# A change to a kernel

A Trainium2 kernel in raw Bass. Each change is traced through the code before it is run; then its result is given, and at the end why.

## The inputs

From the reference program:

~~~python
kernel_name = 'mk_adj_resnorm_d2_adj_r2_4a912c'
~~~

The reference program's inputs, by name, type and shape:

~~~text
x: float32 [5120, 64]
adj: float32 [5120, 5120]
L0_gnn_W_u: float32 [64, 64]
L0_gnn_diag_u: float32 [2048]
L0_gnn_par_u: float32 [2]
L0_gnn_W_i: float32 [64, 64]
L0_gnn_diag_i: float32 [3072]
L0_gnn_par_i: float32 [2]
L0_gnn_ln_gamma: float32 [64]
L0_gnn_ln_beta: float32 [64]
L1_gnn_t: float32 [1]
L1_gnn_B: float32 [64, 64]
L1_gnn_W1: float32 [65, 128]
L1_gnn_b1: float32 [128]
L1_gnn_W2: float32 [128, 64]
L1_gnn_b2: float32 [64]
~~~

## The kernel

This version passes the check below. Parts that the changes do not touch are left out, as marked.

~~~python
from contextlib import ExitStack
import concourse.bass as bass
from concourse import mybir
F32 = mybir.dt.float32
F32R = mybir.dt.float32r
ALU = mybir.AluOpType
ACT = mybir.ActivationFunctionType
AX = mybir.AxisListType
P = 128
D = 64
N = 5120
T = N // P
H = 128
USERS = 2048
LN_EPS = 1e-5
W = 256
NB = N // W
CH = W // P
G = 4
NG = T // G
RAW = 5
U = G // 2
NU = T // U
NAT = 5
DOUBLE = 3
P2_AFTER = {2: [0], 3: [1], 4: [2], 5: [3], **{2 * g - 1: [g] for g in range(4, NG)}}
ADD_AFTER = {5: [0], 6: [1], 7: [2], 8: [3], 10: [4], 12: [5], 14: [6], 16: [7], 18: [8], 19: [9]}
# ... lines 28 to 44 stand in the diff
        def sb(name, shape, dt=F32, scope=ctx):
            return scope.enter_context(nc.sbuf_tensor(name, shape, dt))
        def sem(name):
            return ctx.enter_context(nc.semaphore(name))
        ps = ctx.enter_context(nc.psum_tensor("ps", [P, 8, 512], F32))
        ident = sb("ident", [P, P])
        ident_r = sb("ident_r", [P, P], F32R)
        X = sb("X", [P, T, D])
        stat = sb("stat", [P, T, 2 * D], F32R)
        hT = sb("hT", [P, N])
        diag = sb("diag", [P, T])
        wu = sb("wu", [D, D])
        wi = sb("wi", [D, D])
        pars = sb("pars", [P, 4])
        pp = sb("pp", [P, 2])
        gam = sb("gam", [P, D])
        bet = sb("bet", [P, D])
        b2r = sb("b2r", [P, D])
        BTs = sb("BTs", [D, D])
        w1 = sb("w1", [D, H])
        w1t = sb("w1t", [P, 1])
        b1c = sb("b1c", [P, 1])
# ... lines 67 to 83 stand in the diff
            xsT = sb("xsT", [D, 2, BT * P], scope=before)
            ef = sb("ef", [P, 2, BT * D], scope=before)
        with ExitStack() as second:
# ... lines 87 to 108 stand in the diff
        raw_in = [sem(f"raw_in{s}") for s in range(RAW)]
        id_zero, id_made, id_round = sem("id_zero"), sem("id_made"), sem("id_round")
        pp_made, hb_made = sem("pp_made"), sem("hb_made")
        xs_made, xs_turned, xsT_copied, e_mm, e_made = (sem(n) for n in ("xs_made", "xs_turned", "xsT_copied", "e_mm", "e_made"))
        e_sum, e_hi = sem("e_sum"), sem("e_hi")
        x_doubled, base_made = sem("x_doubled"), sem("base_made")
        hT_zeroed = sem("hT_zeroed")
        hi_ready = sem("hi_ready")
# ... lines 117 to 133 stand in the diff
        out_v = out.rearrange("(t p) d -> p t d", p=P)
        x_v = x.rearrange("(t p) d -> p t d", p=P)
# ... lines 136 to 142 stand in the diff
            return g + NG * (J % 2)
        block = ctx.enter_context(nc.Block())
        @block.sync
        def _(sp):
            sp.dma_start(X[:, :, :], x_v).then_inc(x_in, 16)
            def load_block(J, peeled):
                first_col = J * W if peeled else sp.snap(J * W)
                for g in range(NG):
                    s = g % RAW
                    if not peeled or g >= RAW:
                        done = G // U * (NG * J + g - RAW + 1)
                        sp.wait_ge(lo_dve, done)
                        sp.wait_ge(lo_pool, done)
                    sp.dma_start(raw[:, s, :, :], adj_cols[:, g, :, bass.ds(first_col, W)]).then_inc(raw_in[s], 16)
            load_block(0, True)
            with sp.Fori(1, NB) as J:
                load_block(J, False)
            def load_piece(m, c):
                sp.dma_start(raw2[:, c, :, :], adj_cols[:, m, :, c * PW:(c + 1) * PW]).then_inc(raw2_in[c], 16)
            def store(m):
# ... lines 163 to 178 stand in the diff
                load_group(m)
                store(m - 2)
            store(NG - 2)
            store(NG - 1)
            sp.wait_ge(stored, 16 * NG)
        @block.scalar
        def _(act):
            with nc.allow_non_contiguous_dma("small constants, once"):
                for dst, src in (
                    (diag[:, 0:UT], diag_u.rearrange("(t p) -> p t", p=P)),
                    (diag[:, UT:T], diag_i.rearrange("(t p) -> p t", p=P)),
                    (wu[:, :], W_u), (wi[:, :], W_i),
                    (pars[:, 0:2], par_u.partition_broadcast(P)),
                    (pars[:, 2:4], par_i.partition_broadcast(P)),
                    (gam[:, :], ln_gamma.partition_broadcast(P)),
                    (bet[:, :], ln_beta.partition_broadcast(P)),
                    (b2r[:, :], b2.partition_broadcast(P)),
                    (BTs[:, :], B.rearrange("o d -> d o")),
                    (w1[:, :], W1[0:D, :]),
# ... lines 198 to 200 left out
                    (w2[:, :], W2),
                ):
                    act.dma_start(dst, src).then_inc(consts_in, 16)
            for b in range(NBATCH):
# ... lines 205 to 207 left out
                act.copy(xsT[:, b % 2, :], ps[0:D, BANK_T + 2:BANK_T + 4, :].rearrange("p a c -> p (a c)")).then_inc(xsT_copied, 1)
            def copy_yT(J):
                act.wait_ge(p1_done, NU * J)
                act.copy(yT[:, :], ps[:, BANK_YT, 0:W]).then_inc(yT_copied, 1)
            def keep_tiles(J, peeled):
                for g in range(NG):
                    for half in range(2):
                        u = 2 * (NG * J + g) + half
                        act.wait_ge(t_done, u + 1)
                        if not peeled and half == 0:
                            if g >= DOUBLE:
                                act.wait_ge(p2_done, NG * (J - 1) + g + 1)
                            else:
                                act.wait_ge(y_turned, J)
                        b0 = BANK_T + 2 * half
                        dst = AT[:, slot_of(J, g), :, :, half * 2 * P:(half + 1) * 2 * P]
                        act.copy(dst.rearrange("p h k (r i) -> p r (h k) i", r=2),
                                 ps[:, b0:b0 + 2, :].rearrange("p r (q i) -> p r q i", i=P)).then_inc(at_ready, 1)
            keep_tiles(0, True)
            with act.Fori(1, NB) as J:
# ... lines 228 to 249 stand in the diff
                    act.wait_ge(t2_done, v + 1)
# ... lines 251 to 267 stand in the diff
                split_hi(m, False)
            copy_acc(NG)
        @block.gpsimd
        def _(pool):
            pool.memset(ident[:, :], 0.0).then_inc(id_zero, 1)
# ... lines 273 to 278 stand in the diff
                half = u % 2
                pool.wait_ge(hi_ready, NU * J + u + 1)
                pool.tensor_tensor(nat_lo[:, u % NAT, 1, :], raw[:, u // 2 % RAW, half * U + 1, :],
                                   nat_hi[:, u % NAT, 1, :].bitcast(F32), ALU.subtract).then_inc(lo_pool, 1)
            pool.wait_ge(consts_in, 16 * CONSTS)
            for u in range(NU):
                split_lo(0, u)
                if u % (NU // NBATCH) == NU // NBATCH - 1:
                    b = u // (NU // NBATCH)
                    xb = X[:, b * BT:(b + 1) * BT, :]
                    pool.wait_ge(e_made, NBATCH)
                    pool.tensor_tensor(xb, xb, xb, ALU.add).then_inc(x_doubled, 1)
                    pool.wait_ge(x_doubled, b + 1)
                    pool.tensor_tensor(xb, xb, bet[:, :].unsqueeze(1).to_broadcast([P, BT, D]), ALU.add).then_inc(base_made, 1)
# ... lines 293 to 316 stand in the diff
            def fold(m, peeled):
                for c in range(PIECES):
                    if not peeled and c == PIECES - 1:
                        rstd_of_out(m - 1)
                    n = PIECES * m + c
# ... lines 322 to 340 stand in the diff
            rstd_of_out(NG - 1)
        @block.vector
        def _(dve):
            dve.wait_ge(id_made, 1)
            dve.tensor_copy(ident_r[:, :], ident[:, :]).then_inc(id_round, 1)
# ... lines 346 to 351 stand in the diff
                    dve.wait_ge(xs_turned, b - 1)
                dve.tensor_tensor(xs[:, b % 2, :, :], X[:, b * BT:(b + 1) * BT, :],
                                  diag[:, b * BT:(b + 1) * BT].unsqueeze(2).to_broadcast([P, BT, D]),
                                  ALU.mult).then_inc(xs_made, 1)
            def make_e(b):
                who = 0 if b * BT < UT else 1
                dve.wait_ge(e_mm, b + 1)
                if b == 0:
                    dve.wait_ge(pp_made, 1)
                e = ef[:, b % 2, :]
                dve.scalar_tensor_tensor(e, ps[:, BANK_P2 + b % 2, :], pp[:, who:who + 1],
                                         X[:, b * BT:(b + 1) * BT, :].rearrange("p t d -> p (t d)"),
                                         ALU.mult, ALU.add).then_inc(e_sum, 1)
                dve.wait_ge(e_sum, b + 1)
                dst = stat[:, b * BT:(b + 1) * BT, :]
                ev = e.rearrange("p (t d) -> p t d", d=D)
                dve.tensor_copy(dst[:, :, 0:D], ev).then_inc(e_hi, 1)
                dve.wait_ge(e_hi, b + 1)
                dve.tensor_tensor(dst[:, :, D:2 * D], ev, dst[:, :, 0:D].bitcast(F32), ALU.subtract).then_inc(e_made, 1)
            scale_x(0)
            scale_x(1)
            for b in range(NBATCH):
                make_e(b)
                if b + 2 < NBATCH:
                    scale_x(b + 2)
            def split(J, u, peeled):
                n = NU * J + u
                g, half = u // 2, u % 2
                s = g % RAW
                if half == 0:
                    dve.wait_ge(raw_in[s], 16 * (NG // RAW * J + g // RAW + 1))
                if not peeled or u >= NAT:
                    dve.wait_ge(p1_done, n - NAT + 1)
                dve.tensor_copy(nat_hi[:, u % NAT, :, :], raw[:, s, half * U:(half + 1) * U, :]).then_inc(hi_ready, 1)
                dve.wait_ge(hi_ready, n + 1)
                dve.tensor_tensor(nat_lo[:, u % NAT, 0, :], raw[:, s, half * U, :], nat_hi[:, u % NAT, 0, :].bitcast(F32),
# ... lines 388 to 402 stand in the diff
                dve.tensor_tensor(cols, cols, ps[:, BANK_P2 + g % 2, :], ALU.add).then_inc(h_added, 1)
            for u in range(NU):
                split(0, u, True)
            dve.wait_ge(hT_zeroed, 1)
            with dve.Fori(1, NB) as J:
                for u in range(NU):
                    split(J, u, False)
                    if u == MAKE_Y_AFTER:
                        make_y(J)
# ... lines 412 to 510 stand in the diff
                                                   ost[:, 2, :].unsqueeze(2).to_broadcast(wide), ALU.mult, ALU.mult)
                ins.then_inc(epi_link, 1)
            def split_lo(m, peeled):
                for k in range(T):
                    v = T * m + k
                    dve.wait_ge(hi2_ready, v + 1)
                    dve.tensor_tensor(s_lo[:, k % STAGE, :], ps[:, BANK_T + k % TB, :],
                                      s_hi[:, k % STAGE, :].bitcast(F32), ALU.subtract).then_inc(lo2_ready, 1)
                    if not peeled and 4 <= k and (k - 4) % 2 == 0 and (k - 4) // 2 < EPI:
                        epilogue(m - 1, (k - 4) // 2)
# ... lines 521 to 527 stand in the diff
            for s in range(EPI):
                epilogue(NG - 1, s)
        @block.tensor
        def _(pe):
            pe.wait_ge(id_made, 1)
            pe.wait_ge(consts_in, 16 * CONSTS)
            def turn_xs(b):
                pe.wait_ge(xs_made, b + 1)
                if b:
                    pe.wait_ge(xsT_copied, b)
                for r in range(BT):
                    ins = pe.transpose(ps[0:D, BANK_T + 2 + r // 4, (r % 4) * P:(r % 4 + 1) * P], xs[:, b % 2, r, :], ident[:, :])
                ins.then_inc(xs_turned, 1)
            def mm_e(b):
# ... lines 542 to 544 left out
                w = wu if b * BT < UT else wi
                for r in range(BT):
                    ins = pe.matmul(ps[:, BANK_P2 + b % 2, r * D:(r + 1) * D], xsT[:, b % 2, r * P:(r + 1) * P], w[:, :],
# ... lines 548 to 550 left out
            for b in range(NBATCH):
                if b + 1 < NBATCH:
                    turn_xs(b + 1)
                mm_e(b)
            def turn_tiles(J, u, peeled):
                n = NU * J + u
                pe.wait_ge(lo_dve, n + 1)
                pe.wait_ge(lo_pool, n + 1)
                if not peeled or u >= 2:
                    pe.wait_ge(at_ready, n - 1)
                for r in range(U):
                    for h, part in enumerate((nat_hi, nat_lo)):
                        for k in range(CH):
                            q = h * CH + k
                            ins = pe.transpose(ps[:, BANK_T + u % 2 * U + r, q * P:(q + 1) * P].bitcast(F32R),
                                               part[:, u % NAT, r, k * P:(k + 1) * P], ident_r[:, :])
                ins.then_inc(t_done, 1)
            def mm_y(u):
                for r in range(U):
                    i = u * U + r
                    for part in (nat_hi, nat_lo):
                        ins = pe.matmul(ps[:, BANK_YT, 0:W], stat[:, i, :], part[:, u % NAT, r, :],
                                        start=(i == 0 and part is nat_hi), stop=(i == T - 1 and part is nat_lo))
                ins.then_inc(p1_done, 1)
# ... lines 575 to 581 stand in the diff
                    pe.wait_ge(y_ready, J)
                pe.wait_ge(at_ready, 2 * (NG * (J - 1) + g + 1))
                if g >= 2:
                    pe.wait_ge(h_added, NG * (J - 1) + g - 1)
                for k in range(CH):
                    for h in range(2):
                        ins = pe.matmul(ps[:, BANK_P2 + g % 2, :], ystat[:, k, :], AT[:, slot_of(J - 1, g), h, k, :],
                                        start=(k == 0 and h == 0), stop=(k == CH - 1 and h == 1))
                ins.then_inc(p2_done, 1)
            def block_products(J, peeled):
                turn_tiles(J, 0, peeled)
                for u in range(NU):
                    if u == 0 and not peeled:
                        turn_tiles(J, 1, peeled)
                        turn_y(J)
                    elif u != 1 and u or peeled and u:
                        turn_tiles(J, u, peeled)
                    mm_y(u)
                    if not peeled:
# ... lines 601 to 652 stand in the diff
                    pe.wait_ge(raw2_in[k // KP], 16 * (m + 1))
                if not peeled or k >= TB:
                    pe.wait_ge(lo2_ready, v - TB + 1)
                for r in range(G):
                    ins = pe.transpose(ps[:, BANK_T + k % TB, r * P:(r + 1) * P],
                                       raw2[:, k // KP, r, (k % KP) * P:(k % KP + 1) * P], ident[:, :])
                ins.then_inc(t2_done, 1)
            def mm_az(m, k, peeled):
                pe.wait_ge(lo2_ready, T * m + k + 1)
                if k == 0 and not peeled:
                    pe.wait_ge(acc_copied, m)
                ins = pe.matmul(ps[:, BANK_ACC, :], stat[:, k, :], s_hi[:, k % STAGE, :], start=(k == 0), stop=False)
                if k % KP == KP - 1:
                    ins.then_inc(turned, 1)
                pe.matmul(ps[:, BANK_ACC, :], stat[:, k, :], s_lo[:, k % STAGE, :], start=False,
                          stop=(k == T - 1)).then_inc(p3_done, 1)
# ... lines 669 to 675 stand in the diff
                    if k < T:
                        turn_chunk(m, k, peeled)
                    if k >= LAG:
# ... lines 679 to 685 stand in the diff
            turn_out(NG)
_INS = ["x", "adj", "L0_gnn_W_u", "L0_gnn_diag_u", "L0_gnn_par_u", "L0_gnn_W_i", "L0_gnn_diag_i", "L0_gnn_par_i",
        "L0_gnn_ln_gamma", "L0_gnn_ln_beta", "L1_gnn_t", "L1_gnn_B", "L1_gnn_W1", "L1_gnn_b1", "L1_gnn_W2", "L1_gnn_b2"]
def kernel(**inputs):
    import numpy as _np
    import concourse.bacc as _bacc
    from concourse import mybir as _mybir
    from concourse.bass_utils import run_bass_kernel_spmd as _run
    nc = _bacc.Bacc("TRN2", target_bir_lowering=False, num_devices=1)
    arrays, args = {}, []
    for name in _INS:
# ... lines 697 to 703 left out
~~~

## The check

Each version is built for the chip and then run in the instruction-level simulator with its race detector on. The run must end, and the outputs must be finite and agree with the reference within bounds. A version can fail by a data race, a semaphore race, a deadlock, NaN or inf, wrong values, a read of memory that it has not written, or a refusal by the build. The simulator fills memory that was never written with NaN and refuses most reads of bytes that still belong to an earlier tile. The race detector takes semaphore waits and drains, with what follows from them, as order. Queue order serves between TensorE's matmuls and transposes, except in the row-tile case below; on another engine it does not order a compute instruction's write after an earlier compute instruction's read, whatever the distance. It also counts as data races, when nothing orders them, two engines on one PSUM bank and 32-partition quadrant, reads included; two matmuls from different row tiles of one tiling mode into one bank and quadrant; and two Pool instructions in which different Q7 cores both read or both write the same 16 partitions, the cores being counted from each operand's start partition. A wait on an engine's compute instruction covers its earlier compute instructions. Most reads of SBUF or PSUM bytes last written under another tensor's name are refused, padding included.

## Change 1, to the kernel above

~~~diff
--- before.py
+++ after.py
@@ -28,17 +28,19 @@
 MAKE_Y_AFTER = 3
 BT = 8
 NBATCH = T // BT
+ROUNDS = NG + 3
 PIECES = 4
 PW = N // PIECES
 KP = PW // P
-STAGE = 4
+STAGE = 5
 TB = 4
-LAG = 2
-FOLD_ROWS = 2
+LAG = 3
 BANK_YT, BANK_Y = 0, 1
 BANK_T = 2
 BANK_P2 = 6
 BANK_ACC, BANK_OUT = 0, 1
+BANK_H = 2
+BANK_X1T, BANK_HID, BANK_Z, BANK_U = 4, 5, 0, 1
 def build(nc, x, adj, W_u, diag_u, par_u, W_i, diag_i, par_i, ln_gamma, ln_beta, t, B, W1, b1, W2, b2, out):
     ctx = ExitStack()
     with ctx:
@@ -67,17 +69,17 @@
         tc = sb("tc", [P, 1])
         hbias = sb("hbias", [P, 1])
         w2 = sb("w2", [H, D])
-        minus_half = sb("minus_half", [P, BT])
-        hid = sb("hid", [P, BT * P])
-        accT = hid[:, 0:G * P]
-        dump = hT[:, 0:2 * PW].rearrange("p (a c) -> p a c", a=2)
+        minus_half = sb("minus_half", [P, G])
+        add_halves = sb("add_halves", [P, D])
+        centre = sb("centre", [P, 2, D])
+        hid = sb("hid", [P, G * P])
+        accT = sb("accT", [P, G * P])
         with ExitStack() as first:
             AT = sb("AT", [P, NG + DOUBLE, 2, CH, G * P], F32R, first)
             raw = sb("raw", [P, RAW, G, W], scope=first)
             nat_hi = sb("nat_hi", [P, NAT, U, W], F32R, first)
             nat_lo = sb("nat_lo", [P, NAT, U, W], F32R, first)
             yT = sb("yT", [P, W], scope=first)
-            yf = sb("yf", [P, CH, D], scope=first)
             ystat = sb("ystat", [P, CH, 2 * D], F32R, first)
         with ExitStack() as before:
             xs = sb("xs", [P, 2, BT, D], scope=before)
@@ -87,22 +89,20 @@
             raw2 = sb("raw2", [P, PIECES, G, PW], scope=second)
             s_hi = sb("s_hi", [P, STAGE, G * P], F32R, second)
             s_lo = sb("s_lo", [P, STAGE, G * P], F32R, second)
-            f1 = sb("f1", [P, FOLD_ROWS, PW // 2], scope=second)
-            f2 = sb("f2", [P, FOLD_ROWS, PW // 4], scope=second)
-            f3 = sb("f3", [P, FOLD_ROWS, PW // 8], scope=second)
             Z = sb("Z", [P, T, D], scope=second)
             R = sb("R", [P, T, D], scope=second)
-            hc = sb("hc", [P, 2, BT, D], scope=second)
-            sq = sb("sq", [P, BT, D], scope=second)
-            st = sb("st", [P, 5, BT], scope=second)
-            x1 = sb("x1", [P, 2, BT, D], scope=second)
-            x1b = sb("x1b", [P, BT, D], scope=second)
-            xT = sb("xT", [D, BT * P], scope=second)
+            a = sb("a", [P, 2, G, D], scope=second)
+            sq1 = sb("sq1", [P, G, D + 1], scope=second)
+            sq2 = sb("sq2", [P, G, D + 1], scope=second)
+            st = sb("st", [P, 2, 5, G], scope=second)
+            x1 = sb("x1", [P, 2, G, D], scope=second)
+            xT = sb("xT", [D, G * P], scope=second)
+            f1 = sb("f1", [P, G, PW // 2], scope=second)
             rsp = sb("rsp", [P, T, PIECES], scope=second)
             rst = sb("rst", [P, G], scope=second)
             o = sb("o", [P, G, D], scope=second)
             oz = sb("oz", [P, G, D], scope=second)
-            osq = sb("osq", [P, G, D], scope=second)
+            osq = sb("osq", [P, G, D + 1], scope=second)
             ost = sb("ost", [P, 3, G], scope=second)
         consts_in = sem("consts_in")
         x_in = sem("x_in")
@@ -117,17 +117,19 @@
         lo_dve, lo_pool = sem("lo_dve"), sem("lo_pool")
         t_done, at_ready = sem("t_done"), sem("at_ready")
         p1_done, yT_copied, y_turned = sem("p1_done"), sem("yT_copied"), sem("y_turned")
-        y_sum, y_hi, y_ready = sem("y_sum"), sem("y_hi"), sem("y_ready")
+        y_hi, y_ready = sem("y_hi"), sem("y_ready")
         p2_done, h_added = sem("p2_done"), sem("h_added")
-        h_turned, ln_link, hn_read, x1_ready = sem("h_turned"), sem("ln_link"), sem("hn_read"), sem("x1_ready")
-        var_ready, rstd_ready, orstd_ready, var_eps, half_made = (
-            sem(n) for n in ("var_ready", "rstd_ready", "orstd_ready", "var_eps", "half_made"))
+        add_made, centre_made, eps_set = sem("add_made"), sem("centre_made"), sem("eps_set")
+        h_centred, sq1_made, sum1_ready, rstd1_ready, h_scaled = (
+            sem(n) for n in ("h_centred", "sq1_made", "sum1_ready", "rstd1_ready", "h_scaled"))
+        a_ready, a_summed, a_centred, sq2_made, sum2_ready, rstd2_ready, x1_ready = (
+            sem(n) for n in ("a_ready", "a_summed", "a_centred", "sq2_made", "sum2_ready", "rstd2_ready", "x1_ready"))
+        half_made, orstd_ready = sem("half_made"), sem("orstd_ready")
         x1_turned, xT_copied, z_mm, hid_mm, hid_made, u_mm = (sem(n) for n in ("x1_turned", "xT_copied", "z_mm", "hid_mm", "hid_made", "u_mm"))
         x1b_made, z_copied, z_hi, z_ready, r_ready = (sem(n) for n in ("x1b_made", "z_copied", "z_hi", "z_ready", "r_ready"))
         raw2_in = [sem(f"raw2_in{c}") for c in range(PIECES)]
         t2_done, hi2_ready, lo2_ready, p3_done = sem("t2_done"), sem("hi2_ready"), sem("lo2_ready"), sem("p3_done")
         turned, fold1, fold2, fold3, fold_summed = (sem(n) for n in ("turned", "fold1", "fold2", "fold3", "fold_summed"))
-        act_summed = [sem(f"act_summed{r}") for r in range(FOLD_ROWS, G)]
         acc_copied, o_turned, epi_link = sem("acc_copied"), sem("o_turned"), sem("epi_link")
         stored = sem("stored")
         adj_cols = adj.rearrange("(g r p) c -> p g r c", r=G, p=P)
@@ -136,7 +138,7 @@
         UT = USERS // P
         CONSTS = 15
         RSTD_SCALE = float(D) ** 0.5
-        EPI = 11
+        EPI = 9
         def slot_of(J, g):
             if g >= DOUBLE:
                 return g
@@ -163,16 +165,18 @@
                 first_tile = sp.snap(m * G) if not isinstance(m, int) else m * G
                 sp.wait_ge(epi_link, EPI * (m + 1))
                 sp.dma_start(out_v[:, bass.ds(first_tile, G), :], R[:, bass.ds(first_tile, G), :]).then_inc(stored, 16)
-            sp.wait_ge(p2_done, NB * NG)
             for c in range(PIECES):
+                last = -(-(c + 1) * G * PW // (2 * CH * G * P)) - 1
+                if last < DOUBLE:
+                    sp.wait_ge(p2_done, NG * (NB - 2) + last + 1)
+                else:
+                    sp.wait_ge(p2_done, NG * (NB - 1) + last + 1)
                 load_piece(0, c)
             def load_group(m):
                 for c in range(PIECES):
                     n = PIECES * (m - 1) + c
                     sp.wait_ge(turned, n + 1)
                     sp.wait_ge(fold1, n + 1)
-                    for summed in act_summed:
-                        sp.wait_ge(summed, n + 1)
                     load_piece(m, c)
             load_group(1)
             with sp.Fori(2, NG) as m:
@@ -228,22 +232,46 @@
                 copy_yT(J)
                 keep_tiles(J, False)
             copy_yT(NB)
-            for b in range(NBATCH):
-                act.wait_ge(x1_turned, b + 1)
-                if b >= 1:
-                    act.wait_ge(z_mm, b)
-                    act.wait_ge(hid_mm, b)
-                act.copy(xT[:, :], ps[0:D, BANK_T + 2:BANK_T + 4, :].rearrange("p a c -> p (a c)")).then_inc(xT_copied, 1)
-                act.wait_ge(hid_mm, b + 1)
-                if b == 0:
-                    act.wait_ge(hb_made, 1)
-                if b >= 1:
-                    act.wait_ge(u_mm, b)
-                act.activation(hid[:, :], ps[:, BANK_T + 2:BANK_T + 4, :].rearrange("p a c -> p (a c)"), ACT.Tanh,
-                               bias=hbias[:, 0:1]).then_inc(hid_made, 1)
+            for i in range(ROUNDS):
+                if 2 <= i < NG + 2:
+                    g = i - 2
+                    act.wait_ge(x1_turned, g + 1)
+                    if g >= 1:
+                        act.wait_ge(z_mm, g)
+                        act.wait_ge(hid_mm, g)
+                    act.copy(xT[:, :], ps[0:D, BANK_X1T, :]).then_inc(xT_copied, 1)
+                if 1 <= i < NG + 1:
+                    g = i - 1
+                    act.wait_ge(a_centred, g + 1)
+                    if g >= 1:
+                        act.wait_ge(sum2_ready, g)
+                    if g == 0:
+                        act.wait_ge(eps_set, 3)
+                    act.square(sq2[:, :, 0:D], a[:, g % 2, :, :]).then_inc(sq2_made, 1)
+                if i < NG:
+                    act.wait_ge(h_centred, i + 1)
+                    if i >= 1:
+                        act.wait_ge(sum1_ready, i)
+                    if i == 0:
+                        act.wait_ge(eps_set, 3)
+                    hv = ps[:, BANK_H + i % 2, :].rearrange("p (t w d) -> p t w d", w=2, d=D)
+                    act.square(sq1[:, :, 0:D], hv[:, :, 0, :]).then_inc(sq1_made, 1)
+                if 2 <= i < NG + 2:
+                    g = i - 2
+                    tiles = slice(g * G, (g + 1) * G)
+                    zv = ps[:, BANK_Z, 0:G * D].rearrange("p (t d) -> p t d", d=D)
+                    act.wait_ge(z_mm, g + 1)
+                    act.copy(stat[:, tiles, 0:D], zv).then_inc(z_hi, 1)
+                    act.copy(Z[:, tiles, :], zv).then_inc(z_copied, 1)
+                    act.wait_ge(hid_mm, g + 1)
+                    if g == 0:
+                        act.wait_ge(hb_made, 1)
+                    else:
+                        act.wait_ge(u_mm, g)
+                    act.activation(hid[:, :], ps[:, BANK_HID, :], ACT.Tanh, bias=hbias[:, 0:1]).then_inc(hid_made, 1)
             def copy_acc(m):
                 act.wait_ge(p3_done, T * m)
-                act.copy(accT, ps[:, BANK_ACC, :]).then_inc(acc_copied, 1)
+                act.copy(accT[:, :], ps[:, BANK_ACC, :]).then_inc(acc_copied, 1)
             def split_hi(m, peeled):
                 for k in range(T):
                     v = T * m + k
@@ -251,17 +279,6 @@
                     if not peeled or k >= STAGE:
                         act.wait_ge(p3_done, v - STAGE + 1)
                     act.copy(s_hi[:, k % STAGE, :], ps[:, BANK_T + k % TB, :]).then_inc(hi2_ready, 1)
-                    c = k // KP
-                    if k % KP in (3, 7):
-                        q = (k % KP - 3) // 4
-                        r = FOLD_ROWS + q
-                        if q == 0:
-                            act.wait_ge(raw2_in[c], 16 * (m + 1))
-                        if not peeled or c:
-                            act.wait_ge(act_summed[q], PIECES * m + c)
-                        act.activation(dump[:, q, :], raw2[:, c, r, :], ACT.Copy,
-                                       accum_out=rsp[:, bass.ds(m * G + r, 1), c]).then_inc(act_summed[q], 1)
-            act.wait_ge(r_ready, NBATCH)
             split_hi(0, True)
             with act.Fori(1, NG) as m:
                 copy_acc(m)
@@ -273,6 +290,8 @@
             pool.wait_ge(id_zero, 1)
             pool.affine_select(out=ident[:, :], in_=ident[:, :], compare_op=ALU.not_equal, fill=1.0, base=0,
                                pattern=[[-1, P]], channel_multiplier=1).then_inc(id_made, 1)
+            pool.wait_ge(id_made, 1)
+            pool.tensor_tensor(add_halves[:, :], ident[:, 0:D], ident[:, D:2 * D], ALU.add).then_inc(add_made, 1)
             pool.memset(minus_half[:, :], -0.5).then_inc(half_made, 1)
             pool.memset(hT[:, :], 0.0).then_inc(hT_zeroed, 1)
             def split_lo(J, u):
@@ -293,24 +312,29 @@
             with pool.Fori(1, NB) as J:
                 for u in range(NU):
                     split_lo(J, u)
-            def rstd(k):
-                pool.wait_ge(var_ready, k + 1)
-                pool.tensor_scalar(st[:, 1 + k % 2, :], st[:, 1 + k % 2, :], LN_EPS * D, None, ALU.add).then_inc(var_eps, 1)
-                pool.wait_ge(var_eps, k + 1)
-                pool.tensor_tensor(st[:, 3 + k % 2, :], st[:, 1 + k % 2, :], minus_half[:, :], ALU.pow).then_inc(rstd_ready, 1)
-            def add_b2(b):
-                pool.wait_ge(x1_ready, b + 1)
-                if b >= 1:
-                    pool.wait_ge(r_ready, b)
-                pool.tensor_tensor(x1b[:, :, :], x1[:, b % 2, :, :], b2r[:, :].unsqueeze(1).to_broadcast([P, BT, D]),
-                                   ALU.add).then_inc(x1b_made, 1)
-            pool.wait_ge(half_made, 1)
-            for b in range(NBATCH):
-                rstd(2 * b)
-                if b:
-                    add_b2(b - 1)
-                rstd(2 * b + 1)
-            add_b2(NBATCH - 1)
+            pool.wait_ge(p1_done, NB * NU)
+            for squares in (sq1, sq2, osq):
+                pool.memset(squares[:, :, D], LN_EPS * D).then_inc(eps_set, 1)
+            def rstd(of, i, ready):
+                pool.tensor_tensor(st[:, i % 2, of + 1, :], st[:, i % 2, of, :], minus_half[:, :], ALU.pow).then_inc(ready, 1)
+            for i in range(NG + 1):
+                if i < NG:
+                    pool.wait_ge(sum1_ready, i + 1)
+                    if i >= 2:
+                        pool.wait_ge(h_scaled, i - 1)
+                    rstd(0, i, rstd1_ready)
+                if i >= 1:
+                    pool.wait_ge(sum2_ready, i)
+                    if i >= 3:
+                        pool.wait_ge(x1_ready, i - 2)
+                    rstd(2, i - 1, rstd2_ready)
+                if i < NG:
+                    pool.wait_ge(h_scaled, i + 1)
+                    pool.tensor_tensor(a[:, i % 2, :, :], a[:, i % 2, :, :], X[:, i * G:(i + 1) * G, :], ALU.add).then_inc(a_ready, 1)
+                if i >= 1:
+                    pool.wait_ge(x1_ready, i)
+                    pool.tensor_tensor(R[:, (i - 1) * G:i * G, :], x1[:, (i - 1) % 2, :, :],
+                                       b2r[:, :].unsqueeze(1).to_broadcast([P, G, D]), ALU.add).then_inc(x1b_made, 1)
             def rstd_of_out(m):
                 pool.wait_ge(epi_link, EPI * m + EPI - 1)
                 pool.tensor_tensor(ost[:, 2, :], ost[:, 1, :], minus_half[:, 0:G], ALU.pow).then_inc(orstd_ready, 1)
@@ -322,19 +346,14 @@
                     q = PW // 2
                     pool.wait_ge(raw2_in[c], 16 * (m + 1))
                     if not peeled or c:
-                        pool.wait_ge(fold2, n)
-                    pool.tensor_tensor(f1[:, :, :], raw2[:, c, 0:FOLD_ROWS, 0:q], raw2[:, c, 0:FOLD_ROWS, q:2 * q],
-                                       ALU.add).then_inc(fold1, 1)
+                        pool.wait_ge(fold_summed, n)
+                    pool.tensor_tensor(f1[:, :, :], raw2[:, c, :, 0:q], raw2[:, c, :, q:2 * q], ALU.add).then_inc(fold1, 1)
                     pool.wait_ge(fold1, n + 1)
-                    if not peeled or c:
-                        pool.wait_ge(fold3, n)
                     q //= 2
-                    pool.tensor_tensor(f2[:, :, :], f1[:, :, 0:q], f1[:, :, q:2 * q], ALU.add).then_inc(fold2, 1)
+                    pool.tensor_tensor(f1[:, :, 0:q], f1[:, :, 0:q], f1[:, :, q:2 * q], ALU.add).then_inc(fold2, 1)
                     pool.wait_ge(fold2, n + 1)
-                    if not peeled or c:
-                        pool.wait_ge(fold_summed, n)
                     q //= 2
-                    pool.tensor_tensor(f3[:, :, :], f2[:, :, 0:q], f2[:, :, q:2 * q], ALU.add).then_inc(fold3, 1)
+                    pool.tensor_tensor(f1[:, :, 0:q], f1[:, :, 0:q], f1[:, :, q:2 * q], ALU.add).then_inc(fold3, 1)
             fold(0, True)
             with pool.Fori(1, NG) as m:
                 fold(m, False)
@@ -346,6 +365,10 @@
             dve.wait_ge(consts_in, 16 * CONSTS)
             dve.tensor_tensor(pp[:, :], pars[:, 0:4:2], pars[:, 1:4:2], ALU.mult).then_inc(pp_made, 1)
             dve.scalar_tensor_tensor(hbias[:, :], w1t[:, :], tc[:, 0:1], b1c[:, :], ALU.mult, ALU.add).then_inc(hb_made, 1)
+            dve.wait_ge(add_made, 1)
+            dve.tensor_scalar(centre[:, 0, :], add_halves[:, :], -1.0 / D, None, ALU.add).then_inc(centre_made, 1)
+            dve.wait_ge(centre_made, 1)
+            dve.tensor_tensor(centre[:, 1, :], centre[:, 0, :], gam[:, :], ALU.mult).then_inc(centre_made, 1)
             dve.wait_ge(x_in, 16)
             def scale_x(b):
                 if b >= 2:
@@ -388,15 +411,10 @@
                                   ALU.subtract).then_inc(lo_dve, 1)
             def make_y(J):
                 dve.wait_ge(y_turned, J)
-                yv = ps[:, BANK_Y, 0:CH * P].rearrange("p (k c) -> p k c", c=P)
-                dve.tensor_copy(yf[:, :, :], yv[:, :, 0:D]).then_inc(y_sum, 1)
-                dve.wait_ge(y_sum, 2 * J - 1)
-                dve.tensor_tensor(yf[:, :, :], yf[:, :, :], yv[:, :, D:2 * D], ALU.add).then_inc(y_sum, 1)
-                dve.wait_ge(y_sum, 2 * J)
-                dve.tensor_copy(ystat[:, :, 0:D], yf[:, :, :]).then_inc(y_hi, 1)
+                yv = ps[:, BANK_Y, 0:CH * D].rearrange("p (k d) -> p k d", d=D)
+                dve.tensor_copy(ystat[:, :, 0:D], yv).then_inc(y_hi, 1)
                 dve.wait_ge(y_hi, J)
-                dve.tensor_tensor(ystat[:, :, D:2 * D], yf[:, :, :], ystat[:, :, 0:D].bitcast(F32),
-                                  ALU.subtract).then_inc(y_ready, 1)
+                dve.tensor_tensor(ystat[:, :, D:2 * D], yv, ystat[:, :, 0:D].bitcast(F32), ALU.subtract).then_inc(y_ready, 1)
             def add_h(J, g):
                 dve.wait_ge(p2_done, NG * (J - 1) + g + 1)
                 cols = hT[:, g * G * P:(g + 1) * G * P]
@@ -412,99 +430,81 @@
                     for g in ADD_AFTER.get(u, []):
                         add_h(J, g)
             make_y(NB)
-            links = [0]
-            def link(ins):
-                links[0] += 1
-                ins.then_inc(ln_link, 1)
-                dve.wait_ge(ln_link, links[0])
             def inner_sum(dst, src):
                 return dve.tensor_reduce(dst, src, AX.X, ALU.add)
-            def spread(h, k):
-                link(inner_sum(st[:, 0, :], h))
-                link(dve.scalar_tensor_tensor(h, st[:, 0, :].unsqueeze(2).to_broadcast([P, BT, D]), 1.0 / D, h,
-                                              ALU.mult, ALU.subtract))
-                link(dve.tensor_tensor(sq[:, :, :], h, h, ALU.mult))
-                if k >= 2:
-                    dve.wait_ge(rstd_ready, k - 1)
-                inner_sum(st[:, 1 + k % 2, :], sq[:, :, :]).then_inc(var_ready, 1)
-                dve.wait_ge(var_ready, k + 1)
-            def normalised(dst, h, k):
-                dve.wait_ge(rstd_ready, k + 1)
-                return dve.scalar_tensor_tensor(dst, h, -RSTD_SCALE, st[:, 3 + k % 2, :].unsqueeze(2).to_broadcast([P, BT, D]),
-                                                ALU.mult, ALU.mult)
-            def start_ln1(b):
-                h = hc[:, b % 2, :, :]
-                dve.wait_ge(h_turned, b + 1)
-                hv = ps[:, BANK_T:BANK_T + 2, :].rearrange("p a (t c) -> p (a t) c", c=P)
-                link(dve.tensor_copy(h, hv[:, :, 0:D]))
-                dve.tensor_tensor(h, h, hv[:, :, D:2 * D], ALU.add).then_inc(hn_read, 1)
-                dve.wait_ge(hn_read, b + 1)
-                spread(h, 2 * b)
-            def start_ln2(b):
-                h = hc[:, b % 2, :, :]
-                link(normalised(h, h, 2 * b))
-                link(dve.tensor_tensor(h, h, gam[:, :].unsqueeze(1).to_broadcast([P, BT, D]), ALU.mult))
-                if b == 0:
-                    dve.wait_ge(base_made, NBATCH)
-                link(dve.tensor_tensor(h, h, X[:, b * BT:(b + 1) * BT, :], ALU.add))
-                spread(h, 2 * b + 1)
-            def make_x1(b):
-                if b >= 2:
-                    dve.wait_ge(x1b_made, b - 1)
-                normalised(x1[:, b % 2, :, :], hc[:, b % 2, :, :], 2 * b + 1).then_inc(x1_ready, 1)
-            def make_zr(b):
-                tiles = slice(b * BT, (b + 1) * BT)
-                dve.wait_ge(z_mm, b + 1)
-                dve.tensor_copy(Z[:, tiles, :], ps[:, BANK_ACC, :].rearrange("p (t d) -> p t d", d=D)).then_inc(z_copied, 1)
-                dve.wait_ge(z_copied, b + 1)
-                dve.tensor_copy(stat[:, tiles, 0:D], Z[:, tiles, :]).then_inc(z_hi, 1)
-                dve.wait_ge(z_hi, b + 1)
-                dve.tensor_tensor(stat[:, tiles, D:2 * D], Z[:, tiles, :], stat[:, tiles, 0:D].bitcast(F32),
-                                  ALU.subtract).then_inc(z_ready, 1)
-                dve.wait_ge(u_mm, b + 1)
-                dve.wait_ge(x1b_made, b + 1)
-                dve.tensor_tensor(R[:, tiles, :], ps[:, BANK_OUT, :].rearrange("p (t d) -> p t d", d=D),
-                                  x1b[:, :, :], ALU.add).then_inc(r_ready, 1)
-            for b in range(NBATCH + 2):
-                if b < NBATCH:
-                    add_h(NB, 2 * b)
-                    add_h(NB, 2 * b + 1)
-                    start_ln1(b)
-                if 1 <= b <= NBATCH:
-                    make_x1(b - 1)
-                if b >= 2:
-                    make_zr(b - 2)
-                if b < NBATCH:
-                    start_ln2(b)
+            wide = [P, G, D]
+            for i in range(ROUNDS):
+                if i < NG:
+                    add_h(NB, i)
+                if 1 <= i < NG + 1:
+                    g = i - 1
+                    ag, sg = a[:, g % 2, :, :], st[:, g % 2, :, :]
+                    dve.wait_ge(a_ready, g + 1)
+                    inner_sum(sg[:, 4, :], ag).then_inc(a_summed, 1)
+                    dve.wait_ge(a_summed, g + 1)
+                    dve.scalar_tensor_tensor(ag, sg[:, 4, :].unsqueeze(2).to_broadcast(wide), 1.0 / D, ag,
+                                             ALU.mult, ALU.subtract).then_inc(a_centred, 1)
+                if i >= 3:
+                    g = i - 3
+                    dve.wait_ge(u_mm, g + 1)
+                    dve.wait_ge(x1b_made, g + 1)
+                    rg = R[:, g * G:(g + 1) * G, :]
+                    dve.tensor_tensor(rg, rg, ps[:, BANK_U, 0:G * D].rearrange("p (t d) -> p t d", d=D),
+                                      ALU.add).then_inc(r_ready, 1)
+                if i < NG:
+                    dve.wait_ge(sq1_made, i + 1)
+                    inner_sum(st[:, i % 2, 0, :], sq1[:, :, :]).then_inc(sum1_ready, 1)
+                if 1 <= i < NG + 1:
+                    g = i - 1
+                    dve.wait_ge(sq2_made, g + 1)
+                    inner_sum(st[:, g % 2, 2, :], sq2[:, :, :]).then_inc(sum2_ready, 1)
+                if i < NG:
+                    dve.wait_ge(rstd1_ready, i + 1)
+                    hv = ps[:, BANK_H + i % 2, :].rearrange("p (t w d) -> p t w d", w=2, d=D)
+                    if i >= 2:
+                        dve.wait_ge(x1_ready, i - 1)
+                    dve.scalar_tensor_tensor(a[:, i % 2, :, :], hv[:, :, 1, :], RSTD_SCALE,
+                                             st[:, i % 2, 1, :].unsqueeze(2).to_broadcast(wide),
+                                             ALU.mult, ALU.mult).then_inc(h_scaled, 1)
+                if 1 <= i < NG + 1:
+                    g = i - 1
+                    dve.wait_ge(rstd2_ready, g + 1)
+                    if g >= 2:
+                        dve.wait_ge(x1b_made, g - 1)
+                        dve.wait_ge(x1_turned, g - 1)
+                    dve.scalar_tensor_tensor(x1[:, g % 2, :, :], a[:, g % 2, :, :], -RSTD_SCALE,
+                                             st[:, g % 2, 3, :].unsqueeze(2).to_broadcast(wide),
+                                             ALU.mult, ALU.mult).then_inc(x1_ready, 1)
+                if 2 <= i < NG + 2:
+                    g = i - 2
+                    tiles = slice(g * G, (g + 1) * G)
+                    dve.wait_ge(z_hi, g + 1)
+                    dve.tensor_tensor(stat[:, tiles, D:2 * D], ps[:, BANK_Z, 0:G * D].rearrange("p (t d) -> p t d", d=D),
+                                      stat[:, tiles, 0:D].bitcast(F32), ALU.subtract).then_inc(z_ready, 1)
             def epilogue(m, s):
                 if s:
                     dve.wait_ge(epi_link, EPI * m + s)
                 rows = bass.ds(m * G, G)
-                wide = [P, G, D]
                 if s == 0:
-                    for summed in act_summed:
-                        dve.wait_ge(summed, PIECES * (m + 1))
                     dve.wait_ge(fold_summed, PIECES * (m + 1))
                     ins = inner_sum(rst[:, :], rsp[:, rows, :])
                 elif s == 1:
                     ins = dve.tensor_tensor(oz[:, :, :], Z[:, rows, :], rst[:, :].unsqueeze(2).to_broadcast(wide), ALU.mult)
                 elif s == 2:
                     ins = dve.tensor_tensor(o[:, :, :], R[:, rows, :], oz[:, :, :], ALU.subtract)
-                elif s in (3, 4):
+                elif s == 3:
                     dve.wait_ge(o_turned, m + 1)
-                    half = ps[:, BANK_OUT, :].rearrange("p (r c) -> p r c", c=P)[:, :, (s - 3) * D:(s - 2) * D]
-                    ins = dve.tensor_tensor(o[:, :, :], o[:, :, :], half, ALU.add)
+                    ins = dve.tensor_tensor(o[:, :, :], o[:, :, :],
+                                            ps[:, BANK_OUT, 0:G * D].rearrange("p (r d) -> p r d", d=D), ALU.add)
+                elif s == 4:
+                    ins = inner_sum(ost[:, 0, :], o[:, :, :])
                 elif s == 5:
-                    ins = inner_sum(ost[:, 0, :], o[:, :, :])
-                elif s == 6:
                     ins = dve.scalar_tensor_tensor(o[:, :, :], ost[:, 0, :].unsqueeze(2).to_broadcast(wide), 1.0 / D,
                                                    o[:, :, :], ALU.mult, ALU.subtract)
+                elif s == 6:
+                    ins = dve.tensor_tensor(osq[:, :, 0:D], o[:, :, :], o[:, :, :], ALU.mult)
                 elif s == 7:
-                    ins = dve.tensor_tensor(osq[:, :, :], o[:, :, :], o[:, :, :], ALU.mult)
-                elif s == 8:
                     ins = inner_sum(ost[:, 1, :], osq[:, :, :])
-                elif s == 9:
-                    ins = dve.tensor_scalar(ost[:, 1, :], ost[:, 1, :], LN_EPS * D, None, ALU.add)
                 else:
                     dve.wait_ge(orstd_ready, m + 1)
                     ins = dve.scalar_tensor_tensor(R[:, rows, :], o[:, :, :], -RSTD_SCALE,
@@ -521,7 +521,7 @@
                     if k % KP == KP - 1:
                         c = k // KP
                         dve.wait_ge(fold3, PIECES * m + c + 1)
-                        inner_sum(rsp[:, bass.ds(m * G, FOLD_ROWS), c], f3[:, :, :]).then_inc(fold_summed, 1)
+                        inner_sum(rsp[:, bass.ds(m * G, G), c], f1[:, :, 0:PW // 8]).then_inc(fold_summed, 1)
             split_lo(0, True)
             with dve.Fori(1, NG) as m:
                 split_lo(m, False)
@@ -575,7 +575,8 @@
             def turn_y(J):
                 pe.wait_ge(yT_copied, J)
                 for k in range(CH):
-                    ins = pe.transpose(ps[:, BANK_Y, k * P:(k + 1) * P], yT[:, k * P:(k + 1) * P], ident[:, :])
+                    ins = pe.matmul(ps[:, BANK_Y, k * D:(k + 1) * D], yT[:, k * P:(k + 1) * P], add_halves[:, :],
+                                    start=True, stop=True)
                 ins.then_inc(y_turned, 1)
             def mm_h(J, g):
                 if g == 0:
@@ -601,52 +602,61 @@
                         for g in P2_AFTER.get(u, []):
                             mm_h(J, g)
             pe.wait_ge(id_round, 1)
+            pe.wait_ge(centre_made, 2)
             pe.wait_ge(e_made, NBATCH)
             block_products(0, True)
             with pe.Fori(1, NB) as J:
                 block_products(J, False)
             turn_y(NB)
-            def turn_h(b):
-                pe.wait_ge(h_added, NG * (NB - 1) + 2 * b + 2)
-                if b:
-                    pe.wait_ge(hn_read, b)
-                else:
-                    pe.wait_ge(at_ready, 2 * NB * NG)
-                for r in range(BT):
-                    i = b * BT + r
-                    ins = pe.transpose(ps[:, BANK_T + r // 4, (r % 4) * P:(r % 4 + 1) * P], hT[:, i * P:(i + 1) * P], ident[:, :])
-                ins.then_inc(h_turned, 1)
-            def mm_z(b):
-                pe.wait_ge(x1_ready, b + 1)
-                if b:
-                    pe.wait_ge(hid_made, b)
-                for r in range(BT):
-                    ins = pe.transpose(ps[0:D, BANK_T + 2 + r // 4, (r % 4) * P:(r % 4 + 1) * P], x1[:, b % 2, r, :], ident[:, :])
+            def centre_h(g):
+                pe.wait_ge(h_added, NG * (NB - 1) + g + 1)
+                if g >= 2:
+                    pe.wait_ge(h_scaled, g - 1)
+                elif g == 0:
+                    pe.wait_ge(at_ready, NB * NU)
+                for r in range(G):
+                    i = g * G + r
+                    ins = pe.matmul(ps[:, BANK_H + g % 2, r * P:(r + 1) * P], hT[:, i * P:(i + 1) * P],
+                                    centre[:, :, :].rearrange("p w d -> p (w d)"), start=True, stop=True)
+                ins.then_inc(h_centred, 1)
+            def turn_x1(g):
+                pe.wait_ge(x1_ready, g + 1)
+                if g:
+                    pe.wait_ge(xT_copied, g)
+                for r in range(G):
+                    ins = pe.transpose(ps[0:D, BANK_X1T, r * P:(r + 1) * P], x1[:, g % 2, r, :], ident[:, :])
                 ins.then_inc(x1_turned, 1)
-                pe.wait_ge(xT_copied, b + 1)
-                if b:
-                    pe.wait_ge(z_copied, b)
-                for r in range(BT):
-                    ins = pe.matmul(ps[:, BANK_ACC, r * D:(r + 1) * D], xT[:, r * P:(r + 1) * P], BTs[:, :],
+            def mm_z(g):
+                pe.wait_ge(xT_copied, g + 1)
+                if g:
+                    pe.wait_ge(z_copied, g)
+                    pe.wait_ge(z_ready, g)
+                for r in range(G):
+                    ins = pe.matmul(ps[:, BANK_Z, r * D:(r + 1) * D], xT[:, r * P:(r + 1) * P], BTs[:, :],
                                     start=True, stop=True)
                 ins.then_inc(z_mm, 1)
-                for a in range(2):
-                    ins = pe.matmul(ps[:, BANK_T + 2 + a, :], w1[:, :], xT[:, a * 512:(a + 1) * 512], start=True, stop=True)
-                ins.then_inc(hid_mm, 1)
-                pe.wait_ge(hid_made, b + 1)
-                if b:
-                    pe.wait_ge(r_ready, b)
-                for r in range(BT):
-                    ins = pe.matmul(ps[:, BANK_OUT, r * D:(r + 1) * D], hid[:, r * P:(r + 1) * P], w2[:, :],
+                if g:
+                    pe.wait_ge(hid_made, g)
+                pe.matmul(ps[:, BANK_HID, :], w1[:, :], xT[:, :], start=True, stop=True).then_inc(hid_mm, 1)
+            def mm_u(g):
+                pe.wait_ge(hid_made, g + 1)
+                if g:
+                    pe.wait_ge(r_ready, g)
+                for r in range(G):
+                    ins = pe.matmul(ps[:, BANK_U, r * D:(r + 1) * D], hid[:, r * P:(r + 1) * P], w2[:, :],
                                     start=True, stop=True)
                 ins.then_inc(u_mm, 1)
-            for b in range(NBATCH):
-                mm_h(NB, 2 * b)
-                mm_h(NB, 2 * b + 1)
-                turn_h(b)
-                if b:
-                    mm_z(b - 1)
-            mm_z(NBATCH - 1)
+            for i in range(ROUNDS):
+                if i < NG:
+                    mm_h(NB, i)
+                if 2 <= i < NG + 2:
+                    turn_x1(i - 2)
+                if i >= 3:
+                    mm_u(i - 3)
+                if i < NG:
+                    centre_h(i)
+                if 2 <= i < NG + 2:
+                    mm_z(i - 2)
             def turn_chunk(m, k, peeled):
                 v = T * m + k
                 if k % KP == 0:
@@ -669,7 +679,8 @@
             def turn_out(m):
                 pe.wait_ge(acc_copied, m)
                 for r in range(G):
-                    ins = pe.transpose(ps[:, BANK_OUT, r * P:(r + 1) * P], hid[:, r * P:(r + 1) * P], ident[:, :])
+                    ins = pe.matmul(ps[:, BANK_OUT, r * D:(r + 1) * D], accT[:, r * P:(r + 1) * P], add_halves[:, :],
+                                    start=True, stop=True)
                 ins.then_inc(o_turned, 1)
             def row_group(m, peeled):
                 for k in range(T + LAG):
@@ -679,7 +690,10 @@
                         mm_az(m, k - LAG, peeled)
                     if k == 3 and not peeled:
                         turn_out(m)
-            pe.wait_ge(r_ready, NBATCH)
+            pe.wait_ge(hid_made, NG)
+            pe.wait_ge(z_ready, NG)
+            pe.wait_ge(z_copied, NG)
+            pe.wait_ge(r_ready, NG)
             row_group(0, True)
             with pe.Fori(1, NG) as m:
                 row_group(m, False)
~~~

### Trace

1. Hunks in the diff's order.
 - Constants: ROUNDS=13, STAGE 5, LAG 3, banks H=2/3, X1T=4, HID=5, Z=0, U=1.
 - Buffers: `add_halves`, `centre`, separate `accT`, 4-tile `hid`; `yf` removed; second scope reshaped (`a`, `sq1`, `sq2`, `st`, `f1`).
 - Semaphores: the LN links are replaced; `act_summed` is removed; EPI=9.
 - Sync: per-piece waits for `raw2`, and load_group loses `act_summed`.
 - Scalar: 13 rounds; it now writes `stat` hi and `Z` from bank 0; the row sums on it are gone.
 - Pool: `add_halves`, epsilon columns, rstd, residual add, b2 add, in-place fold over four rows.
 - Vector: `centre`, shorter make_y, rounds, nine-step epilogue, fold sum over G rows.
 - PE: matmuls with `add_halves` and `centre`, split x1/z/u stages, new waits before the row groups.

2. Space. The permanent part is 1024 (idents) + 10240 + 20480 + 20480 + 160 + 512 + 24 + 768 + 256 + 512 + 16 + 256 + 16 + 256 + 512 + 2048 + 2048 = 59608 B. First scope is 106496+20480+10240+10240+1024+1024 = 149504 B. The sum is 209112 B, against 208 KiB = 212992 B in the Trainium skill's SBUF page. Second scope ends near 145.3 KB, so it is smaller. It fits, with padding.

3. Does `raw2` land on AT while PE still reads it? A piece is 20480 B and a slot is 8192 B, so `last` is 2, 4, 7, 9. Slots 0-2 were last filled at J=18 (J=19 uses 10-12) and are read by mm_h(19, g), count 180+g+1; the wait is 183. Slots 4, 7, 9 need 195, 198, 200, which are the values waited for. Closed.

4. Aliases of the other second-scope tensors. `Z` starts at 102400, inside slot 12 (98304-106496). Slot 12 is read by mm_h(20,2), issued on PE before mm_z(0) in round 2, and ACT writes Z after `z_mm`. `R`, `a` and `sq1` cover raw; `st`, `x1`, `xT`, `f1`, `osq` cover nat buffers. Pool's `wait_ge(p1_done, 400)` orders it after all of those readers, and `h_centred` does so for ACT and `sq1_made` for DVE. No overlap stays open.

5. Is `add_halves` written before PE reads it? Pool increments `add_made`, DVE waits for it and makes `centre` twice, and PE waits `centre_made` 2. The value is I[c,d]+I[c,d+64], so turn_y yields hi+lo. `centre` subtracts 1/64 across 128 rows, which is the mean of the summed halves. The positive RSTD_SCALE fits h minus mean; the negative one fits the second LN, where mean minus a is formed. The arithmetic agrees.

6. Pool now reads X without waiting `base_made`. The last base add comes after split_lo(0,19). `p1_done` 400 implies PE waited `lo_pool` 400, a later Pool instruction, and a wait on it covers the earlier ones. Closed.

7. Epsilon columns: `sq1[:, :, D]` is set by Pool under its own name; ACT waits `eps_set` 3 before its first square, and DVE waits `sq1_made`. `sq2` follows the same way and `osq` through later chains. All 65 columns are written before the reduction.

8. Round order for deadlock. In round 0, PE runs mm_h, DVE add_h, PE centre_h, ACT square, DVE sum1, Pool rstd1, DVE h_scaled, Pool a_ready. In round 5, DVE waits a_ready 5 (Pool iteration 4), u_mm 3 (PE round 5, needing hid_made 3 from ACT round 4), sq1_made 6, sq2_made 5, then rstd1_ready 6 and rstd2_ready 5, both after sums it has already issued. PE mm_z(3) needs z_ready 3, from DVE round 4. Round 12 has mm_u(9) with hid_made 10 from ACT round 11, and the R add. It advances.

9. Reuse of small buffers. `a` is overwritten after x1_ready i-1; `st` row 1 after h_scaled i-1, row 3 after x1_ready i-2; row 4 is covered through sq2_made, whose ACT waited a_centred; `x1` waits x1b_made and x1_turned. Those hold.

10. Banks 2/3: centre_h(0) waits at_ready 400, every read by keep_tiles. ACT squares from bank 2+i%2, and DVE's read of the same bank follows sq1_made. centre_h(2) waits h_scaled 1. Bank 4: xT_copied. Bank 5: hid_made. Bank 1: y_ready, then r_ready. No conflict there.

11. Bank 0 in the z stage. For g=0 in round 2, ACT runs `act.copy(stat[:, tiles, 0:D], zv).then_inc(z_hi, 1)` and next `act.copy(Z[:, tiles, :], zv).then_inc(z_copied, 1)`; both read `ps[:, BANK_Z, ...]`. DVE runs `dve.wait_ge(z_hi, g + 1)` and then a subtraction whose in0 is `ps[:, BANK_Z, 0:G * D]`. Is the second ACT copy ordered against this DVE read? z_hi=1 is given by the first copy, which says nothing of the one after it. DVE never waits `z_copied`: its other waits in the round (among them `rstd2_ready` and `sq2_made`) concern instructions before it. In the other direction, none of ACT's waits requires this group's `z_ready` before the Z copy. So ACT reads bank 0, all four quadrants, while DVE reads bank 0.

12. The Trainium skill's PSUM page says a ScalarE read with a VectorE read on one bank and quadrant raises the collision, and the check counts reads. The next mm_z waits both z_copied and z_ready, which protects only the later PE write. The same pair is open for g=5 and g=9.

13. Row groups. T=40 is a multiple of STAGE=5, so slots stay aligned; ACT waits p3_done v-4, and PE issues mm_az(k-5) at step k-2, so LAG 3 does not stall. The in-place `f1` halves write exactly what input 0 reads, and fold_summed guards reuse. `accT` is rewritten after p3_done T*m, which is later than turn_out(m-1).

14. The build, space, values and progress show no fault. The unordered reads of bank 0 by ACT and DVE exist on every schedule, from round 2 on. The forecast is a data race on that PSUM bank.

Verdict before the run: it fails with a data race (chance of passing: 4 in 100).

### Result

The version failed with a data race.

~~~text
PsumBankConflict: PSUM bank conflict (core 0): DVE READ(ps) and the earlier Activation READ(ps) both use PSUM bank 0, partitions 0-31, and nothing orders them: the earlier instruction is Activation instruction #448 and engine DVE is only synchronized with Activation instructions through #447.
Prior Instruction I-574 : ACT TensorCopy out=[dt.float32@Z_set:[[2560, 128], [1, 256]]] in=[dt.float32@ps_set:[[4096, 128], [1, 256]]]  update:S[z_copied]++1
Current Instruction I-1778 : DVE TensorTensor wait:S[z_hi]>=1 out=[dt.float32r@stat_set+64:[[5120, 128], [128, 4], [1, 64]]] in=[dt.float32@ps_set:[[4096, 128], [1, 256]], dt.float32@stat_set:[[5120, 128], [128, 4], [1, 64]]] op=AluOpType.subtract  update:S[z_ready]++1
~~~

## Trying a fix

Step 11 found it: Activation #448 (I-574) is the `Z` copy, and `z_hi` covers ACT only through #447, so I-1778 may read bank 0 beside it. The subtraction must wait for `z_copied`, which also covers the earlier `stat` copy. No other printed read pair lacks such order.

~~~diff
--- before.py
+++ after.py
@@ -479,5 +479,5 @@
                     g = i - 2
                     tiles = slice(g * G, (g + 1) * G)
-                    dve.wait_ge(z_hi, g + 1)
+                    dve.wait_ge(z_copied, g + 1)
                     dve.tensor_tensor(stat[:, tiles, D:2 * D], ps[:, BANK_Z, 0:G * D].rearrange("p (t d) -> p t d", d=D),
                                       stat[:, tiles, 0:D].bitcast(F32), ALU.subtract).then_inc(z_ready, 1)
~~~

`z_copied` belongs to the later ACT copy, so reaching `g + 1` puts both bank 0 reads and the `stat` write before the subtraction. ACT issues that copy with no further wait, so no cycle arises; the next increment follows `z_mm`, which needs `z_ready`. `z_hi` keeps counting without a waiter, and space is unchanged. What remains is a later fault that this first race hid, in the row groups or in left-out lines. Chance of passing: 88 in 100.

The patched version passed the check.

The pass confirms the one-line patch, in the simulator; the patched version was not run on a chip. It cures the fault: both ACT reads of bank 0 now come before the subtraction. It gives up only the freedom to start that subtraction before the `Z` copy ends, which was the fault itself, and keeps the rest of the change. `z_hi` is left without a waiter, and the printed code shows no other place to mend.

## Why change 1 failed

The deciding rule is in the Trainium skill's PSUM page: two engines may not access one bank and quadrant at once, reads included. That page measured ScalarE-read with VectorE-read raising `PSUM_COLLISION`, mostly with wrong data, so the result on a chip could be wrong as well.

Before the change, DVE alone read bank 0 here: it copied to `Z`, and the split worked from `Z` in SBUF.

The trace in hindsight. The forecast was right. Step 11 decided it, by pairing the wait on `z_hi` with the second ACT read; step 12 gave the bank rule.

To carry over. When a change lets two engines access one PSUM bank and quadrant, check that every access of the one is ordered against every access of the other, reads included and in either direction. A wait on the compute instruction that yields an operand covers that instruction and the earlier compute instructions of its engine, but not a later read of the same bank. Waits on the next matmul do not order the two readers.
